# A change to a kernel

A Trainium2 kernel in raw Bass. Each change is traced through the code before it is run; then its result is given, and at the end why.

## The inputs

The reference program's inputs, by name, type and shape:

~~~text
L0_attn_x: float32 [8, 256, 256]
L0_attn_Wq: float32 [256, 2048]
L0_attn_bq: float32 [2048]
L0_attn_Wk: float32 [256, 512]
L0_attn_bk: float32 [512]
L0_attn_Wv: float32 [256, 512]
L0_attn_bv: float32 [512]
L0_attn_Wo: float32 [2048, 256]
L0_attn_bo: float32 [256]
L0_ffn_router_w: float32 [64, 256]
L0_ffn_w1: float32 [64, 96, 256]
L0_ffn_v1: float32 [64, 96, 256]
L0_ffn_w2: float32 [64, 96, 256]
~~~

## The kernel

This version passes the check below. Parts that the changes do not touch are left out, as marked.

~~~python
import concourse.bass as bass
from concourse import mybir
from contextlib import ExitStack, contextmanager
import numpy as np
B, S, D = 8, 256, 256
P = 128
T = B * S
TILES = T // P
KD = D // P
H, DH, KV = 16, 128, 4
G = H // KV
E, TOPK, F, C = 64, 8, 96, 32
EG = 4
GROUPS = E // EG
ROW = D + E
BLOCKS = 4
BT = T // BLOCKS
EPS = 1e-5
SCALE = 1.0 / float(np.sqrt(DH))
LOWEST = -3.0e38
STEPS = 16
WORK_PER_BLOCK = KV * (G + 1) + KD + STEPS + 4 + 2
CHUNK = 256
CHUNKS = T // CHUNK
HALF = GROUPS // 2
SPLITS = KD + 2 + 2
class Tally:
    def __init__(self, sem):
        self.sem, self.fixed, self.turn = sem, 0, None
    def add(self, n=1):
        self.fixed += n
        return self.now()
    def now(self, back=0):
        value = self.fixed - back
        return value if self.turn is None else self.turn + value
@contextmanager
def turns(engine, count, rates):
    with engine.Fori(0, count) as i:
        before = [t.fixed for t, _ in rates]
        for t, per in rates:
            t.turn = i * per
        yield i
        for (t, per), was in zip(rates, before):
            assert t.fixed - was == per, (t.fixed - was, per)
    for t, per in rates:
        t.fixed += per * (count - 1)
        t.turn = None
def macaron_kernel(nc, x_in, wq_in, bq_in, wk_in, bk_in, wv_in, bv_in, wo_in, bo_in, router_in, up_in, down_in, out):
    f32, f32r, i32, u32 = mybir.dt.float32, mybir.dt.float32r, mybir.dt.int32, mybir.dt.uint32
    ALU, ACT, AX = mybir.AluOpType, mybir.ActivationFunctionType, mybir.AxisListType
    ds = bass.ds
    table = nc.dram_tensor("token_table", (T + 1, ROW), f32).ap()
    ctx = ExitStack()
    with ctx:
        def sem(name):
            return ctx.enter_context(nc.semaphore(name))
        def sb(stack, name, shape, dt=f32):
            return stack.enter_context(nc.sbuf_tensor(name, shape, dt))
# ... lines 59 to 71 left out
        slot_token = sb(ctx, "slot_token", [P, GROUPS])
        slot_index = sb(ctx, "slot_index", [P, GROUPS], u32)
        slot_weight = sb(ctx, "slot_weight", [P, GROUPS])
        held_token = sb(ctx, "held_token", [P, GROUPS])
# ... lines 76 to 94 stand in the diff
                    xnT = sb(router, "xnT", [P, 2, 2, KD, P])
                    logits = sb(router, "logits", [P, TILES, E])
                    top8 = sb(router, "top8", [P, TILES, 8])
                    struck = sb(router, "struck", [P, TILES, E])
                    chosen = sb(router, "chosen", [P, TILES // 2, 2, E])
                    expw = sb(router, "expw", [P, TILES, E])
                    wsum = sb(router, "wsum", [P, 2, TILES])
                    key_i32 = sb(router, "key_i32", [P, T // 2], i32)
                    key_of_column = sb(router, "key_of_column", [P, T // 2])
                    keys = sb(router, "keys", [P, T // 2])
# ... lines 105 to 110 stand in the diff
                    slotsT = sb(experts, "slotsT", [P, 2, KD, P])
                    gate = sb(experts, "gate", [P, 2, F])
                    hidden = sb(experts, "hidden", [P, 2, F])
                    hiddenT = sb(experts, "hiddenT", [F, 2, P])
# ... lines 115 to 120 stand in the diff
            q = [sb(attention, f"q_{n}", [P, 2, G, BT], f32r) for n in ("hi", "lo")]
            k = [sb(attention, f"k_{n}", [P, 2, BT], f32r) for n in ("hi", "lo")]
            v = [sb(attention, f"v_{n}", [P, 4, KV * DH], f32r) for n in ("hi", "lo")]
            probs = sb(attention, "probs", [P, 2, 4, S])
            probsT = [sb(attention, f"probsT_{n}", [P, 2, 2, S], f32r) for n in ("hi", "lo")]
            o = [sb(attention, f"o_{n}", [P, 2, 2, S], f32r) for n in ("hi", "lo")]
# ... lines 127 to 129 left out
            rowinv = sb(attention, "rowinv", [P, 2, 4])
        bank = [ctx.enter_context(nc.psum_tensor(f"bank{n}", [P, 512], f32)) for n in range(8)]
# ... lines 132 to 139 stand in the diff
        key_raw = sem("key_raw")
        key_ready = sem("key_ready")
        setup_link = sem("setup_link")
# ... lines 143 to 146 left out
        xn_ready = sem("xn_ready")
# ... lines 148 to 150 left out
        logits_ready = sem("logits_ready")
        top8_ready = sem("top8_ready")
        shifted = sem("shifted")
        exps = sem("exps")
# ... lines 155 to 160 stand in the diff
        slot_raw = sem("slot_raw")
# ... lines 162 to 169 stand in the diff
        gate_ready = sem("gate_ready")
        hidden_ready = sem("hidden_ready")
        hiddenT_raw = sem("hiddenT_raw")
        hiddenT_ready = sem("hiddenT_ready")
        down_done = sem("down_done")
# ... lines 175 to 180 left out
        sum_link = [sem(f"sum_link{n}") for n in range(2)]
# ... lines 182 to 190 left out
        work_ready = sem("work_ready")
# ... lines 192 to 199 left out
        probsT_taken = sem("probsT_taken")
        y_raw = sem("y_raw")
# ... lines 202 to 207 stand in the diff
                       + [("q", g, 0) for g in range(G)])
        def fills(n, last):
            if last and n >= 12:
                return []
            kv = (n // 4 + 1) % KV
            r = n % 4
            more = [("k", 0, kv), ("q", 0, kv)] if r == 0 else [("q", r, kv)]
            if n == 11 and not last:
                more += [("xT", h, 0) for h in range(KD)]
            tile = {14: 0, 15: 1, 0: 2, 16: 2, 1: 3}.get(n)
            if tile is not None:
                more.append(("v", tile, 0))
            return more
        block = ctx.enter_context(nc.Block())
        @block.sync
        def _(sp):
            for n in range(4):
                sp.dma_start(x[:, 4 * n:4 * n + 4, :],
# ... lines 226 to 244 stand in the diff
                    for half in range(2):
                        sp.dma_start(rows[half, :, 2 * n:2 * n + 2, 0:D],
                                     xn[:, 4 * n + half:4 * n + half + 3:2, :]).then_inc(table_written, 16)
                sp.wait_ge(weights_ready, weights_seen.add())
# ... lines 249 to 268 stand in the diff
                sp.wait_ge(x_final, final_seen.add())
                sp.dma_start(out[2 * n * P:2 * (n + 1) * P, :].rearrange("(a p) d -> p a d", p=P),
                             x[:, 2 * n:2 * n + 2, :]).then_inc(out_stored, 16)
            sp.wait_ge(out_stored, 16 * (TILES // 2))
        @block.gpsimd
        def _(pool):
            nc.gpsimd.memset(ident[:], 0.0).then_inc(setup_link, 1)
            nc.gpsimd.iota(token_i32[:], pattern=[[1, CHUNK]], base=0, channel_multiplier=0).then_inc(setup_link, 1)
            nc.gpsimd.memset(zero_row[:], 0.0).then_inc(setup_link, 1)
            pool.wait_ge(setup_link, 3)
# ... lines 279 to 282 left out
            pool.dma_start(table[T:T + 1, :], zero_row[0:1, :]).then_inc(zero_stored, 16)
            raw, tops, exp_seen = Tally(key_raw), Tally(top8_ready), Tally(exps)
            masks, inv, slot_seen = Tally(chosen_ready), Tally(winv_ready), Tally(slot_ready)
            written = Tally(table_written)
            moved, weighed = Tally(slotsT_raw), Tally(weight_ready)
            def expert_layer():
                for half in range(2):
                    nc.gpsimd.iota(key_i32[64 * half:64 * half + 64, :], pattern=[[-1, 4], [-1024, 2], [-8, P]],
                                    base=T - 4 * half, channel_multiplier=0).then_inc(key_raw, 1)
                    pool.wait_ge(key_raw, raw.add())
                nc.gpsimd.tensor_copy(key_of_column[:], key_i32[:]).then_inc(key_ready, 1)
                pool.wait_ge(top8_ready, tops.add())
                nc.gpsimd.tensor_tensor(expw[:], logits[:], top8[:, :, 0:1].to_broadcast([P, TILES, E]),
                                        ALU.subtract).then_inc(shifted, 1)
                pool.wait_ge(chosen_ready, masks.add())
                pool.wait_ge(exps, exp_seen.add())
# ... lines 299 to 304 stand in the diff
                pool.wait_ge(slot_ready, slot_seen.add(2))
                pool.wait_ge(table_written, written.add(160))
                pool.wait_ge(zero_stored, 16)
                nc.gpsimd.memset(sumT[:], 0.0).then_inc(sumT_zeroed, 1)
                for g in range(GROUPS):
                    if g >= 4:
                        pool.wait_ge(slotsT_raw, moved.add())
                        pool.wait_ge(weight_ready, weighed.add())
                    nc.gpsimd.indirect_dma_start(
                        out=slots[:, g % 4, :], out_offset=None, in_=table[:, :],
                        in_offset=bass.IndirectOffsetOnAxis(ap=slot_index[:, g:g + 1], axis=0),
# ... lines 316 to 349 stand in the diff
        def _(act):
            xnT_seen, logits_seen, shift_seen = Tally(xnT_raw), Tally(logits_raw), Tally(shifted)
            sT_seen, up_seen, hT_seen, down_seen = Tally(slotsT_raw), Tally(up_done), Tally(hiddenT_raw), Tally(down_done)
            weight_seen, vars_seen = Tally(weight_ready), Tally(var_ready)
# ... lines 354 to 356 left out
            def slot_step(s, parity, nxt, cur, prev):
                if prev:
                    act.wait_ge(hiddenT_raw, hT_seen.add())
                    nc.scalar.copy(hiddenT[:, 1 - parity, :], bank[5 - parity][0:F, 0:P]).then_inc(hiddenT_ready, 1)
                if nxt:
                    act.wait_ge(slotsT_raw, sT_seen.add())
                    nc.scalar.copy(slotsT[:, 1 - parity, :, :].rearrange("p k t -> p (k t)"),
                                   bank[1 - parity][:, 0:KD * P]).then_inc(slotsT_ready, 1)
                if cur:
                    act.wait_ge(up_done, up_seen.add())
                    nc.scalar.activation(gate[:, parity, :], bank[2 + parity][:, 0:F], ACT.Silu).then_inc(gate_ready, 1)
                if prev:
                    act.wait_ge(weight_ready, weight_seen.add())
                    act.wait_ge(down_done, down_seen.add())
                    nc.scalar.activation(y_parts[:, ds(s - 1, 1), 0, :].rearrange("p a d -> p (a d)"), bank[7 - parity][:, 0:D],
                                         ACT.Identity, scale=slot_weight[:, ds(s - 1, 1)]).then_inc(y_high, 1)
            def expert_layer(layer):
                deviations()
                with turns(nc.scalar, 4, [(xnT_seen, 2), (logits_seen, 1)]) as i:
                    for pair in range(2):
                        act.wait_ge(xnT_raw, xnT_seen.add())
                        nc.scalar.copy(xnT[:, pair].rearrange("p t k c -> p (t k c)"), bank[pair][:]).then_inc(xnT_ready, 1)
                    act.wait_ge(logits_raw, logits_seen.add())
                    nc.scalar.copy(logits[:, ds(i * 4, 4), :].rearrange("p t e -> p (t e)"),
                                   bank[2][:, 0:4 * E]).then_inc(logits_ready, 1)
                act.wait_ge(shifted, shift_seen.add())
                nc.scalar.activation(expw[:], expw[:], ACT.Exp).then_inc(exps, 1)
                act.wait_ge(slotsT_raw, sT_seen.add())
                nc.scalar.copy(slotsT[:, 0, :, :].rearrange("p k t -> p (k t)"), bank[0][:, 0:KD * P]).then_inc(slotsT_ready, 1)
                slot_step(0, 0, True, True, False)
                with turns(nc.scalar, 3, [(hT_seen, 4), (sT_seen, 4), (up_seen, 4), (weight_seen, 4), (down_seen, 4)]) as i:
                    for u in range(4):
# ... lines 389 to 394 stand in the diff
                with nc.scalar.Fori(0, CHUNKS) as c:
                    with nc.scalar.If(most >= c * CHUNK):
                        act.wait_ge(onehot_free[layer], 2 + c * 2 + 2)
# ... lines 398 to 403 stand in the diff
            uses = [0]
            def take_high(dst, bias=None):
                act.wait_ge(work_ready, work_seen.add())
                src = work_ps[uses[0] % 2]
                uses[0] += 1
                src = src[:] if dst.ndim == 2 else src[:].rearrange("p (h s) -> p h s", h=2)
                if bias is None:
                    nc.scalar.copy(dst, src).then_inc(work_high, 1)
                else:
                    nc.scalar.activation(dst, src, ACT.Identity, bias=bias).then_inc(work_high, 1)
# ... lines 414 to 432 left out
            def step(n, last=False):
# ... lines 434 to 438 left out
                jobs = fills(n, last)
                for head in range(2):
                    if not (last and n == 15):
                        exps_of(n + 1, head)
                    if head == 0 and jobs:
                        take_fill(*jobs.pop(0))
                if n == STEPS:
                    output()
                for job in jobs:
                    take_fill(*job)
# ... lines 449 to 454 stand in the diff
            for job in first_fills:
                take_fill(*job)
# ... lines 457 to 468 left out
        def _(dve):
            linked = Tally(link)
            def tie(ins):
                ins.then_inc(link, 1)
                dve.wait_ge(link, linked.add())
            nc.vector.sem_inc(down_free, 2)
            tie(nc.vector.memset(quadrant[:], 0.0))
            for j in range(EG):
# ... lines 477 to 487 stand in the diff
                for a in range(TILES):
                    if first and a % 4 == 0:
                        dve.wait_ge(x_loaded[a // 4], 16)
                    last = nc.vector.bn_stats(stats[:, a, :], x[:, a, :])
                tie(last)
# ... lines 493 to 507 left out
            def slot_step(s, parity, u, cur, prev):
                if cur:
                    dve.wait_ge(gathered[u], arrived[u].add(16))
                    tie(nc.vector.tensor_tensor(weight4[:, parity, :], slots[:, u, ds(s + D, EG, step=GROUPS)],
                                                quadrant[:], ALU.mult))
                    nc.vector.tensor_reduce(slot_weight[:, ds(s, 1)], weight4[:, parity, :], AX.X, ALU.add).then_inc(weight_ready, 1)
                    dve.wait_ge(gate_ready, gates_seen.add())
                    nc.vector.tensor_tensor(hidden[:, parity, :], gate[:, parity, :], bank[2 + parity][:, F:2 * F],
                                            ALU.mult).then_inc(hidden_ready, 1)
                if prev:
                    dve.wait_ge(y_high, high_seen.add())
                    nc.vector.scalar_tensor_tensor(
                        y_parts[:, ds(s - 1, 1), 1, :].rearrange("p a d -> p (a d)"), bank[7 - parity][:, 0:D],
                        slot_weight[:, ds(s - 1, 1)],
                        y_parts[:, ds(s - 1, 1), 0, :].rearrange("p a d -> p (a d)").bitcast(f32),
                        ALU.mult, ALU.subtract).then_inc(down_free, 1)
            def expert_layer(layer):
                first = layer == 0
                layer_norm_stats(first)
                for a in range(TILES):
                    nc.vector.tensor_scalar(xn[:, a, :], x[:, a, :], mean[:, a:a + 1], rstd[:, a:a + 1],
                                            ALU.subtract, ALU.mult).then_inc(xn_ready, 1)
                for a in range(TILES):
                    if a % 4 == 0:
                        dve.wait_ge(logits_ready, logits_seen.add())
                    last = nc.vector.max(top8[:, a, :], logits[:, a, :])
                last.then_inc(top8_ready, 1)
                dve.wait_ge(top8_ready, 1 if first else 2)
                for a in range(TILES):
                    last = nc.vector.match_replace(struck[:, a, :], top8[:, a, :], logits[:, a, :], LOWEST)
                tie(last)
                nc.vector.tensor_scalar(chosen[:].rearrange("p i h e -> p h i e"),
                                        struck[:].rearrange("p (h i) e -> p h i e", h=2), 0.99 * LOWEST, None,
                                        ALU.is_lt).then_inc(chosen_ready, 1)
                dve.wait_ge(key_ready, key_seen.add())
                for n in range(2):
                    dve.wait_ge(chosenT_raw, pairs_seen.add())
                    last = nc.vector.tensor_tensor(keys[:, 512 * n:512 * n + 512], bank[n][:],
                                                   key_of_column[:, 512 * n:512 * n + 512], ALU.mult)
                tie(last)
                for n in range(C // 8):
# ... lines 549 to 557 stand in the diff
                tie(nc.vector.tensor_copy(merged[:, C:2 * C], best[E:P, :]))
                for n in range(C // 8):
                    last = nc.vector.max(first_keys(n), merged[:])
                    if n < C // 8 - 1:
                        tie(last)
                        tie(nc.vector.match_replace(merged[:], first_keys(n), merged[:], -1.0))
                last.then_inc(first_ready, 1)
                dve.wait_ge(slot_raw, slot_seen.add())
                for dst in (slot_token, slot_index):
                    nc.vector.tensor_scalar(dst[:], bank[4][:, 0:GROUPS], -1.0, float(T), ALU.mult, ALU.add).then_inc(slot_ready, 1)
                dve.wait_ge(slot_ready, 2 * layer + 2)
                tie(nc.vector.scalar_tensor_tensor(held_token[:], slot_token[:], float(T), slot_token[:], ALU.is_lt, ALU.mult))
                nc.vector.tensor_reduce(last_token[:, 0:1], held_token[:], AX.X, ALU.max).then_inc(last_token_ready, 1)
                slot_step(0, 0, 0, True, False)
                dve.wait_ge(last_token_raw, layer + 1)
                tie(nc.vector.reduce_max(last_token[0:1, 1:2], bank[5][0:1, 0:P], AX.X))
                nc.vector.tensor_copy(limit[:], last_token[0:1, 1:2]).then_inc(limit_ready, 1)
                with turns(nc.vector, 3, [(linked, 4), (gates_seen, 4), (high_seen, 4)] + [(t, 16) for t in arrived]) as i:
                    for u in range(4):
                        slot_step(i * 4 + 1 + u, (1 + u) % 2, (1 + u) % 4, True, True)
                for s in range(13, GROUPS + 1):
                    slot_step(s, s % 2, s % 4, s < GROUPS, True)
                dve.wait_ge(limit_ready, layer + 1)
# ... lines 581 to 586 stand in the diff
                                onehot[:, half, :, :], token_of_column[:].unsqueeze(1).to_broadcast([P, HALF, CHUNK]),
                                slot_token[:, HALF * half:HALF * half + HALF].unsqueeze(2).to_broadcast([P, HALF, CHUNK]),
                                ALU.is_equal).then_inc(onehot_ready[layer], 1)
# ... lines 590 to 596 stand in the diff
                    nc.vector.tensor_tensor(xa, xa, bank[n][:], ALU.add).then_inc(x_final, 1)
                dve.wait_ge(x_final, TILES // 2 * (layer + 1))
            def first_keys(n):
                return slot_keys[:, 8 * n:8 * n + 8]
            expert_layer(0)
            dve.wait_ge(small_loaded, 80)
            nc.vector.tensor_scalar(bq[:], bq[:], SCALE, None, ALU.mult).then_inc(bq_scaled, 1)
            dve.wait_ge(bq_scaled, 1)
            high_work, pT_high = Tally(work_high), Tally(probsT_high)
            scores_seen, exp_seen, y_seen = Tally(scores_ready), Tally(exp_ready), Tally(y_ready)
# ... lines 607 to 613 left out
            def take_low(hi, lo, bias=None):
                dve.wait_ge(work_high, high_work.add())
                src = work_ps[uses[0] % 2]
                uses[0] += 1
                src = src[:] if hi.ndim == 2 else src[:].rearrange("p (h s) -> p h s", h=2)
                if bias is None:
                    nc.vector.tensor_tensor(lo, src, hi.bitcast(f32), ALU.subtract).then_inc(work_taken, 1)
                else:
                    nc.vector.scalar_tensor_tensor(lo, src, bias, hi.bitcast(f32), ALU.add, ALU.subtract).then_inc(work_taken, 1)
# ... lines 623 to 635 left out
            def normalise_probs(n):
                dve.wait_ge(exp_ready, exp_seen.add(4))
# ... lines 638 to 648 left out
            def step(n, i=None, last=False):
# ... lines 650 to 652 left out
                for head in range(2):
                    dve.wait_ge(probsT_high, pT_high.add())
                    nc.vector.tensor_tensor(probsT[1][:, head].rearrange("p c s -> p (c s)"), probsT_ps[head][:],
                                            probsT[0][:, head].rearrange("p c s -> p (c s)").bitcast(f32),
                                            ALU.subtract).then_inc(probsT_taken, 1)
                jobs = fills(n, last)
# ... lines 659 to 662 left out
                for job in jobs:
                    take_fill(*job)
                if n == 9 and not last:
                    normalise_tokens(i)
                take_low(*[t[:, n % 2, :, :] for t in o], bv[:, kv:kv + 1])
# ... lines 668 to 674 stand in the diff
            maxima(0)
            normalise_probs(0)
            step(0)
            with turns(nc.vector, BLOCKS - 1, [(linked, 16), (high_work, WORK_PER_BLOCK - 2), (pT_high, 32),
# ... lines 679 to 684 left out
            dve.wait_ge(work_taken, len(first_fills) + BLOCKS * WORK_PER_BLOCK - (1 + G) - KD - 2)
            nc.vector.sem_inc(attention_done, 1)
            expert_layer(1)
        @block.tensor
        def _(pe):
            mm = nc.tensor.matmul
# ... lines 691 to 697 stand in the diff
                pe.wait_ge(gathered[u], arrived[u].add(16))
                for kd in range(KD):
# ... lines 700 to 706 stand in the diff
                if nxt:
# ... lines 708 to 726 stand in the diff
                    for pair in range(2):
                        pe.wait_ge(xn_ready, xn_seen.add(2))
                        for t in range(2):
                            for kd in range(KD):
# ... lines 731 to 734 left out
                    for pair in range(2):
                        pe.wait_ge(xnT_ready, xnT_seen.add())
                        if pair == 0 and logits_taken.now() > 0:
                            pe.wait_ge(logits_ready, logits_taken.now())
# ... lines 739 to 751 left out
                for j in range(EG):
                    last = mm(bank[4][32 * j:32 * j + 32, 0:GROUPS], slot_keys[:], ident[0:E, GROUPS * j:GROUPS * j + GROUPS],
                              start=True, stop=True, tile_position=(0, 32 * j))
# ... lines 755 to 761 stand in the diff
                pe.wait_ge(down_free, free_seen.now() + 2)
                pe.wait_ge(limit_ready, layer + 1)
                most = nc.tensor.value_load(limit[0:1, 0:1], min_val=0, max_val=T)
                with nc.tensor.Fori(0, CHUNKS) as c:
                    with nc.tensor.If(most >= c * CHUNK):
                        pe.wait_ge(sum_free[layer], c + 1)
                        for half in range(2):
                            pe.wait_ge(onehot_ready[layer], c * 2 + half + 1)
# ... lines 770 to 776 left out
                            last.then_inc(onehot_free[layer], 1)
                pe.wait_ge(sumT_ready, layer + 1)
# ... lines 779 to 789 left out
            exp_seen, scored, uses = Tally(exp_ready), [False], [0]
            issued = Tally(work_taken)
            last_use = {}
            def work(*needed):
                back = min([1] + [uses[0] - last_use[what] for what in needed])
                if issued.turn is not None or issued.fixed > back:
                    pe.wait_ge(work_taken, issued.now(back=back))
# ... lines 797 to 803 left out
            def on_chip(what):
                pe.wait_ge(work_taken, issued.now(back=uses[0] - last_use[what]))
            def project(what, n, kv, *needed):
# ... lines 807 to 817 left out
                last.then_inc(work_ready, 1)
                last_use[(what, n) if what in "qv" else what] = uses[0]
            def scores(n):
# ... lines 821 to 823 left out
                for head in range(2):
                    if scored[0]:
                        pe.wait_ge(exp_ready, exp_seen.add(2))
# ... lines 827 to 859 left out
            def step(n, last=False):
# ... lines 861 to 866 left out
                jobs = fills(n, last)
# ... lines 868 to 877 left out
                for c in range(2):
                    product = three(ps[:].rearrange("p (h s) -> p h s", h=2), [a[:, 2 * bb + c, kv * DH:kv * DH + DH] for a in v],
                                    [a[:, :, c, :] for a in probsT], c == 0, c == 1)
                product.then_inc(work_ready, 1)
# ... lines 882 to 892 stand in the diff
                for n in range(1, STEPS + 1):
# ... lines 894 to 923 left out
~~~

## The check

Each version is built for the chip and then run in the instruction-level simulator with its race detector on. The run must end, and the outputs must be finite and agree with the reference within bounds. A version can fail by a data race, a semaphore race, a deadlock, NaN or inf, wrong values, a read of memory that it has not written, or a refusal by the build. The simulator fills memory that was never written with NaN and refuses most reads of bytes that still belong to an earlier tile.

## Change 1, to the kernel above

~~~diff
--- before.py
+++ after.py
@@ -76,19 +76,26 @@
         last_token = sb(ctx, "last_token", [P, 2])
         limit = sb(ctx, "limit", [1, 1], i32)
         zero_row = sb(ctx, "zero_row", [1, ROW])
+        UP, DOWN = EG * KD * 2 * F, EG * D
+        def homes(stack, name, count):
+            ups, downs = sb(stack, f"up_{name}", [P, count, UP]), sb(stack, f"down_{name}", [F, count, DOWN])
+            return [(ups[:, n, :].rearrange("p (j k f) -> p j k f", j=EG, k=KD), downs[:, n, :].rearrange("f (j d) -> f j d", j=EG),
+                     sem(f"loaded_{name}{n}")) for n in range(count)]
+        with ExitStack() as lent:
+            homes_q = homes(lent, "q", 4)
         wq = [sb(ctx, f"wq_{n}", [P, KD, H * DH], f32r) for n in ("hi", "lo")]
         wk = [sb(ctx, f"wk_{n}", [P, KD, KV * DH], f32r) for n in ("hi", "lo")]
         wv = [sb(ctx, f"wv_{n}", [P, KD, KV * DH], f32r) for n in ("hi", "lo")]
+        with ExitStack() as lent:
+            homes_o = homes(lent, "o", 3)
         wo = [sb(ctx, f"wo_{n}", [P, H, D], f32r) for n in ("hi", "lo")]
         moe = ExitStack()
         with moe:
-            piece = sb(moe, "piece", [P, 2048])
-            down_w = sb(moe, "down_w", [F, 2, EG, D])
             with ExitStack() as ring:
-                up_w = sb(ring, "up_w", [P, 4, EG, KD, 2 * F])
+                homes_r = homes(ring, "r", 3)
             with ExitStack() as ring:
                 onehot = sb(ring, "onehot", [P, 2, HALF, CHUNK], f32r)
-                sb(ring, "up_w_rest", [P, 2048])
+                sb(ring, "rest_of_homes", [P, 3 * (UP + DOWN) - 2 * HALF * CHUNK])
                 router = ExitStack()
                 with router:
                     xn = sb(router, "xn", [P, TILES, D])
@@ -105,6 +112,7 @@
                     best = sb(router, "best", [P, C])
                     merged = sb(router, "merged", [E, 2 * C])
                     slot_keys = sb(router, "slot_keys", [E, C])
+                    pieces = [sb(router, f"piece{n}", [P, 2048]) for n in range(3)]
                 experts = ExitStack()
                 with experts:
                     slots = sb(experts, "slots", [P, 4, ROW])
@@ -115,6 +123,7 @@
                     weight4 = sb(experts, "weight4", [P, 2, EG])
                     y_parts = sb(experts, "y_parts", [P, GROUPS, 2, D], f32r)
                     sumT = sb(experts, "sumT", [P, KD, T])
+                    wo_piece = sb(experts, "wo_piece", [P, 2048])
         with ExitStack() as attention:
             xn4 = sb(attention, "xn4", [P, 4, D])
             xT = [sb(attention, f"xT_{n}", [P, KD, BT], f32r) for n in ("hi", "lo")]
@@ -132,8 +141,8 @@
         scores_ps, probsT_ps, work_ps, out_ps = bank[0:2], bank[2:4], bank[4:6], bank[6:8]
         x_loaded = [sem(f"x_loaded{n}") for n in range(4)]
         small_loaded = sem("small_loaded")
-        piece_loaded = sem("piece_loaded")
-        piece_high = sem("piece_high")
+        piece_loaded = [sem(f"piece_loaded{n}") for n in range(5)]
+        weights_high = sem("weights_high")
         weights_split = sem("weights_split")
         bq_scaled = sem("bq_scaled")
         constants = sem("constants")
@@ -155,6 +164,7 @@
         chosen_ready = sem("chosen_ready")
         masked = sem("masked")
         winv_ready = sem("winv_ready")
+        wsum_ready = sem("wsum_ready")
         weights_ready = sem("weights_ready")
         chosenT_raw = sem("chosenT_raw")
         first_ready = sem("first_ready")
@@ -162,8 +172,6 @@
         slot_ready = sem("slot_ready")
         table_written = sem("table_written")
         gathered = [sem(f"gathered{n}") for n in range(4)]
-        up_loaded = [sem(f"up_loaded{n}") for n in range(4)]
-        down_loaded = [sem(f"down_loaded{n}") for n in range(2)]
         slotsT_raw = sem("slotsT_raw")
         slotsT_ready = sem("slotsT_ready")
         up_done = sem("up_done")
@@ -202,6 +210,22 @@
         yT_ready = sem("yT_ready")
         y_ready = sem("y_ready")
         attention_done = sem("attention_done")
+        layer_homes = [homes_r + homes_o, homes_q + homes_r + homes_o]
+        def home(layer, g):
+            places = layer_homes[layer]
+            return places[g % len(places)]
+        def loads_before(layer, g):
+            place = home(layer, g)[2]
+            return sum(home(l, n)[2] is place for l in range(2) for n in range(GROUPS) if (l, n) <= (layer, g))
+        def halves(t, n):
+            return [w[:, n * H // 2:(n + 1) * H // 2, :] for w in t]
+        splits = [(pieces[kd][:], wq_in[kd * P:kd * P + P, :], [(pieces[kd][:], *[w[:, kd, :] for w in wq])], SCALE) for kd in range(KD)]
+        both = pieces[2][:].rearrange("p (w k n) -> p w k n", w=2, k=KD)
+        splits.append((None, None, [(both[:, n], *[w[:] for w in t]) for n, t in enumerate((wk, wv))], 1.0))
+        wide = wo_piece[:].rearrange("p (h d) -> p h d", d=D)
+        for n in range(2):
+            splits.append((wide, wo_in[n * T // 2:(n + 1) * T // 2, :].rearrange("(h p) d -> p h d", p=P),
+                           [(wide, *halves(wo, n))], 1.0))
         def place(n):
             return n // 4 % KV, n % 4 // 2, n % 2
         first_fills = ([("xT", h, 0) for h in range(KD)] + [("v", t, 0) for t in range(2)] + [("k", 0, 0)]
@@ -226,19 +250,16 @@
                              x_in[512 * n:512 * n + 512, :].rearrange("(a p) d -> p a d", p=P)).then_inc(x_loaded[n], 16)
             for dst, src in ((router_w, router_in), (bq, bq_in), (bk, bk_in), (bv, bv_in), (bo, bo_in)):
                 sp.dma_start(dst[:], src).then_inc(small_loaded, 16)
-            xn_seen, weights_seen = Tally(xn_ready), Tally(weights_ready)
-            ups_seen, downs_seen = Tally(up_done), Tally(down_done)
-            def load_up(g, slot):
-                sp.dma_start(up_w[:, slot, :, :, :], up_in[ds(g * P, P), :].rearrange(
-                    "p (j k f) -> p j k f", j=EG, k=KD)).then_inc(up_loaded[slot], 16)
-            def load_down(g, slot):
-                sp.dma_start(down_w[:, slot, :, :], down_in[ds(g * F, F), :].rearrange(
-                    "f (j d) -> f j d", j=EG)).then_inc(down_loaded[slot], 16)
-            def expert_layer():
-                for g in range(4):
-                    load_up(g, g)
-                for g in range(2):
-                    load_down(g, g)
+            for n in range(KD):
+                sp.dma_start(splits[n][0], splits[n][1]).then_inc(piece_loaded[n], 16)
+            for n, src in enumerate((wk_in, wv_in)):
+                sp.dma_start(both[:, n], src.rearrange("(k p) n -> p k n", p=P)).then_inc(piece_loaded[2], 16)
+            xn_seen, weights_seen, downs_seen = Tally(xn_ready), Tally(weights_ready), Tally(down_done)
+            def load(layer, g):
+                up_home, down_home, loaded = home(layer, g)
+                sp.dma_start(up_home, up_in[g * P:g * P + P, :].rearrange("p (j k f) -> p j k f", j=EG, k=KD)).then_inc(loaded, 16)
+                sp.dma_start(down_home, down_in[g * F:g * F + F, :].rearrange("f (j d) -> f j d", j=EG)).then_inc(loaded, 16)
+            def expert_layer(layer):
                 rows = table[0:T, :].rearrange("(h p b) e -> h p b e", h=2, p=P)
                 for n in range(4):
                     sp.wait_ge(xn_ready, xn_seen.add(4))
@@ -249,20 +270,26 @@
                 for half in range(2):
                     sp.dma_start(rows[half, :, :, D:ROW],
                                  expw[:, half:TILES:2, :]).then_inc(table_written, 16)
-                with turns(sp, 3, [(ups_seen, 4), (downs_seen, 4)]) as i:
-                    for u in range(4):
-                        sp.wait_ge(up_done, ups_seen.add())
-                        load_up(i * 4 + u + 4, u)
-                        sp.wait_ge(down_done, downs_seen.add())
-                        load_down(i * 4 + u + 2, u % 2)
-                ups_seen.add(4)
-                for u in range(2):
+                ahead = len(layer_homes[layer])
+                for g in range(ahead, GROUPS):
                     sp.wait_ge(down_done, downs_seen.add())
-                    load_down(14 + u, u)
-                downs_seen.add(2)
-            expert_layer()
+                    load(layer, g)
+                downs_seen.add(ahead)
+            for g in range(len(layer_homes[0])):
+                load(0, g)
+            expert_layer(0)
+            sp.wait_ge(down_done, downs_seen.now())
+            sp.dma_start(splits[3][0], splits[3][1]).then_inc(piece_loaded[3], 16)
+            sp.wait_ge(weights_split, 5)
+            sp.dma_start(splits[4][0], splits[4][1]).then_inc(piece_loaded[4], 16)
+            sp.wait_ge(work_ready, len(first_fills) + len(fills(0, False)) + 1 + (BLOCKS - 1) * (WORK_PER_BLOCK - 2)
+                       + sum(len(fills(n, True)) + 1 for n in range(1, 11)) + len(fills(11, True)))
+            for g in range(len(homes_q)):
+                load(1, g)
             sp.wait_ge(attention_done, 1)
-            expert_layer()
+            for g in range(len(homes_q), len(layer_homes[1])):
+                load(1, g)
+            expert_layer(1)
             final_seen = Tally(x_final)
             final_seen.add(TILES // 2)
             for n in range(TILES // 2):
@@ -299,6 +326,8 @@
                 nc.gpsimd.tensor_tensor(
                     expw[:].rearrange("p (h i) e -> p h i e", h=2), expw[:].rearrange("p (h i) e -> p h i e", h=2),
                     chosen[:].rearrange("p i h e -> p h i e"), ALU.mult).then_inc(masked, 1)
+                pool.wait_ge(masked, masks.now())
+                nc.gpsimd.tensor_reduce(wsum[:, 0, :], expw[:], AX.X, ALU.add).then_inc(wsum_ready, 1)
                 pool.wait_ge(winv_ready, inv.add())
                 nc.gpsimd.tensor_tensor(expw[:], expw[:], wsum[:, 1, :].unsqueeze(2).to_broadcast([P, TILES, E]),
                                         ALU.mult).then_inc(weights_ready, 1)
@@ -316,34 +345,19 @@
                     ).then_inc(gathered[g % 4], 16)
                 moved.add(4)
                 weighed.add(4)
+            def split_low(n):
+                for m, (whole, hi, lo) in enumerate(splits[n][2]):
+                    pool.wait_ge(weights_high, sum(len(p[2]) for p in splits[:n]) + m + 1)
+                    if splits[n][3] == 1.0:
+                        nc.gpsimd.tensor_tensor(lo, whole, hi.bitcast(f32), ALU.subtract).then_inc(weights_split, 1)
+                    else:
+                        nc.gpsimd.scalar_tensor_tensor(lo, whole, splits[n][3], hi.bitcast(f32), ALU.mult,
+                                                       ALU.subtract).then_inc(weights_split, 1)
+            for n in range(3):
+                split_low(n)
             expert_layer()
-            half_wo = H // 2
-            jobs = [[(piece[:], wq_in[kd * P:kd * P + P, :], [w[:, kd, :] for w in wq], SCALE)] for kd in range(KD)]
-            jobs += [[(piece[:, 1024 * n:1024 * n + 1024].rearrange("p (k n) -> p k n", k=KD),
-                       src.rearrange("(k p) n -> p k n", p=P), [w[:] for w in parts], None)
-                      for n, (src, parts) in enumerate(((wk_in, wk), (wv_in, wv)))]]
-            jobs += [[(piece[:].rearrange("p (h d) -> p h d", d=D),
-                       wo_in[n * half_wo * DH:(n + 1) * half_wo * DH, :].rearrange("(h p) d -> p h d", p=P),
-                       [w[:, n * half_wo:(n + 1) * half_wo, :] for w in wo], None)] for n in range(2)]
-            loads, scaled, parts_done = Tally(piece_loaded), Tally(setup_link), 0
-            scaled.add(3)
-            for job in jobs:
-                if parts_done:
-                    pool.wait_ge(weights_split, parts_done)
-                for dst, src, _, _ in job:
-                    pool.dma_start(dst, src).then_inc(piece_loaded, 16)
-                    loads.add(16)
-                pool.wait_ge(piece_loaded, loads.now())
-                for whole, _, _, scale in job:
-                    if scale is not None:
-                        nc.gpsimd.tensor_scalar(whole, whole, scale, None, ALU.mult).then_inc(setup_link, 1)
-                        pool.wait_ge(setup_link, scaled.add())
-                for whole, _, (hi, lo), _ in job:
-                    nc.gpsimd.tensor_copy(hi, whole).then_inc(piece_high, 1)
-                pool.wait_ge(piece_high, parts_done + len(job))
-                for whole, _, (hi, lo), _ in job:
-                    nc.gpsimd.tensor_tensor(lo, whole, hi.bitcast(f32), ALU.subtract).then_inc(weights_split, 1)
-                parts_done += len(job)
+            for n in range(3, 5):
+                split_low(n)
             pool.wait_ge(attention_done, 1)
             expert_layer()
         @block.scalar
@@ -389,6 +403,8 @@
                         slot_step(i * 4 + 1 + u, (1 + u) % 2, True, True, True)
                 for s in range(13, GROUPS + 1):
                     slot_step(s, s % 2, s < GROUPS - 1, s < GROUPS, True)
+                if layer == 0:
+                    split_high(3)
                 act.wait_ge(limit_ready, layer + 1)
                 act.wait_ge(sumT_zeroed, layer + 1)
                 most = nc.scalar.value_load(limit[0:1, 0:1], min_val=0, max_val=T)
@@ -398,6 +414,12 @@
                         nc.scalar.copy(sumT[:, :, ds(c * CHUNK, CHUNK)],
                                        bank[0][:].rearrange("p (k t) -> p k t", k=KD)).then_inc(sum_free[layer], 1)
                 nc.scalar.drain().then_inc(sumT_ready, 1)
+            def split_high(n):
+                act.wait_ge(piece_loaded[n], 16 * (2 if splits[n][0] is None else 1))
+                for whole, hi, _ in splits[n][2]:
+                    nc.scalar.activation(hi, whole, ACT.Copy, scale=splits[n][3]).then_inc(weights_high, 1)
+            for n in range(3):
+                split_high(n)
             expert_layer(0)
             work_seen, pT_seen = Tally(work_ready), Tally(probsT_raw)
             scores_seen, max_seen, y_seen = Tally(scores_ready), Tally(negmax_ready), Tally(y_raw)
@@ -449,6 +471,7 @@
                 take_high(o[0][:, n % 2, :, :], bv[:, kv:kv + 1])
                 if n == STEPS:
                     uses[0] += 2
+            split_high(4)
             act.wait_ge(small_loaded, 80)
             act.wait_ge(bq_scaled, 1)
             deviations()
@@ -477,11 +500,12 @@
                 last = nc.vector.memset(quadrant[32 * j:32 * j + 32, j:j + 1], 1.0)
             tie(last)
             logits_seen, key_seen, pairs_seen = Tally(logits_ready), Tally(key_ready), Tally(chosenT_raw)
-            masked_seen, slot_seen, gates_seen = Tally(masked), Tally(slot_raw), Tally(gate_ready)
+            slot_seen, gates_seen = Tally(slot_raw), Tally(gate_ready)
             high_seen, sums_seen = Tally(y_high), Tally(sums_raw)
             for layer in range(2):
                 nc.vector.sem_inc(onehot_free[layer], 2)
                 nc.vector.sem_inc(sum_free[layer], 1)
+                nc.vector.sem_inc(sum_link[layer], 1)
             arrived = [Tally(s) for s in gathered]
             roots_seen = Tally(root_ready)
             def layer_norm_stats(first):
@@ -549,9 +573,8 @@
                     tie(nc.vector.max(best[:, 8 * n:8 * n + 8], keys[:]))
                     if n < C // 8 - 1:
                         tie(nc.vector.match_replace(keys[:], best[:, 8 * n:8 * n + 8], keys[:], -1.0))
-                    if n == 1:
-                        dve.wait_ge(masked, masked_seen.add())
-                        tie(nc.vector.tensor_reduce(wsum[:, 0, :], expw[:], AX.X, ALU.add))
+                    if n == 2:
+                        dve.wait_ge(wsum_ready, layer + 1)
                         tie(nc.vector.reciprocal(wsum[:, 1, :], wsum[:, 0, :]))
                         nc.vector.tensor_scalar(wsum[:, 1, :], wsum[:, 1, :], 0.5, None, ALU.mult).then_inc(winv_ready, 1)
                 nc.vector.tensor_copy(merged[:, 0:C], best[0:E, :])
@@ -581,6 +604,7 @@
                 most = nc.vector.value_load(limit[0:1, 0:1], min_val=0, max_val=T)
                 with nc.vector.Fori(0, CHUNKS) as c:
                     with nc.vector.If(most >= c * CHUNK):
+                        dve.wait_ge(sum_link[layer], c + 1)
                         for half in range(2):
                             dve.wait_ge(onehot_free[layer], c * 2 + half + 1)
                             nc.vector.tensor_tensor(
@@ -590,7 +614,6 @@
                         dve.wait_ge(onehot_ready[layer], c * 2 + 2)
                         nc.vector.tensor_scalar(slot_token[:], slot_token[:], -float(CHUNK), None,
                                                 ALU.add).then_inc(sum_link[layer], 1)
-                        dve.wait_ge(sum_link[layer], c + 1)
                 for n in range(TILES // 2):
                     dve.wait_ge(sums_raw, sums_seen.add())
                     xa = x[:, 2 * n:2 * n + 2, :].rearrange("p a d -> p (a d)")
@@ -668,7 +691,7 @@
                 if n == STEPS:
                     output(i)
             layer_norm_stats(False)
-            dve.wait_ge(weights_split, SPLITS)
+            dve.wait_ge(weights_split, SPLITS - 2)
             normalise_tokens(0)
             for job in first_fills:
                 take_fill(*job)
@@ -691,7 +714,6 @@
             xn_seen, xnT_seen, logits_taken = Tally(xn_ready), Tally(xnT_ready), Tally(logits_ready)
             chosen_seen, keys_seen = Tally(chosen_ready), Tally(first_ready)
             arrived = [Tally(s) for s in gathered]
-            up_in_seen, down_in_seen = [Tally(s) for s in up_loaded], [Tally(s) for s in down_loaded]
             sT_seen, hidden_seen, hT_seen = Tally(slotsT_ready), Tally(hidden_ready), Tally(hiddenT_ready)
             free_seen = Tally(down_free)
             def transpose_slots(s, parity, u):
@@ -700,7 +722,7 @@
                     last = nc.tensor.transpose(bank[parity][:, kd * P:kd * P + P],
                                                slots[:, u, kd * P:kd * P + P], ident[:])
                 last.then_inc(slotsT_raw, 1)
-            def slot_step(s, parity, nxt, cur, prev):
+            def slot_step(layer, s, parity, nxt, cur, prev):
                 if prev:
                     pe.wait_ge(hidden_ready, hidden_seen.add())
                     nc.tensor.transpose(bank[5 - parity][0:F, 0:P], hidden[:, 1 - parity, :], ident[:]).then_inc(hiddenT_raw, 1)
@@ -708,19 +730,20 @@
                     transpose_slots(s + 1, 1 - parity, (s + 1) % 4)
                 if cur:
                     pe.wait_ge(slotsT_ready, sT_seen.add())
-                    pe.wait_ge(up_loaded[s % 4], up_in_seen[s % 4].add(16))
+                    up_home, _, loaded = home(layer, s)
+                    pe.wait_ge(loaded, 32 * loads_before(layer, s))
                     for kd in range(KD):
                         for j in range(EG):
                             last = mm(bank[2 + parity][32 * j:32 * j + 32, 0:2 * F], slotsT[:, parity, kd, 32 * j:32 * j + 32],
-                                      up_w[:, s % 4, j, kd, :], start=kd == 0, stop=kd == KD - 1, tile_position=(0, 32 * j))
+                                      up_home[:, j, kd, :], start=kd == 0, stop=kd == KD - 1, tile_position=(0, 32 * j))
                     last.then_inc(up_done, 1)
                 if prev:
                     pe.wait_ge(hiddenT_ready, hT_seen.add())
-                    pe.wait_ge(down_loaded[1 - parity], down_in_seen[1 - parity].add(16))
+                    down_home = home(layer, s - 1)[1]
                     pe.wait_ge(down_free, free_seen.add())
                     for j in range(EG):
                         last = mm(bank[7 - parity][32 * j:32 * j + 32, 0:D], hiddenT[:, 1 - parity, 32 * j:32 * j + 32],
-                                  down_w[:, 1 - parity, j, :], start=True, stop=True, tile_position=(0, 32 * j))
+                                  down_home[:, j, :], start=True, stop=True, tile_position=(0, 32 * j))
                     last.then_inc(down_done, 1)
             def expert_layer(layer):
                 for n in range(4):
@@ -755,7 +778,7 @@
                 last.then_inc(slot_raw, 1)
                 transpose_slots(0, 0, 0)
                 for s in range(GROUPS + 1):
-                    slot_step(s, s % 2, s < GROUPS - 1, s < GROUPS, s > 0)
+                    slot_step(layer, s, s % 2, s < GROUPS - 1, s < GROUPS, s > 0)
                     if s == 0:
                         pe.wait_ge(last_token_ready, layer + 1)
                         nc.tensor.transpose(bank[5][0:1, 0:P], last_token[:, 0:1], ident[:]).then_inc(last_token_raw, 1)
@@ -882,11 +905,12 @@
                 last_use["o"] = uses[0]
                 if n == STEPS:
                     output()
-            pe.wait_ge(weights_split, SPLITS)
+            pe.wait_ge(weights_split, SPLITS - 2)
             pe.wait_ge(xn4_ready, xn4_seen.add())
             for n, job in enumerate(first_fills):
                 project(*job, *(["xT"] if n == KD else []))
             scores(0)
+            pe.wait_ge(weights_split, SPLITS)
             step(0)
             with turns(nc.tensor, BLOCKS - 1, [(issued, WORK_PER_BLOCK), (xn4_seen, 1), (pT_taken, 32), (probs_seen, 16),
                                                (exp_seen, 64), (yT_seen, KD)]):
~~~

### Trace

1. Hunks in order.
   - Allocation: `homes_q` is lent under wq/wk and `homes_o` under wo; `homes_r` replaces `up_w`, `down_w` and `piece`; `pieces` go in router and `wo_piece` in experts.
   - Semaphores: `piece_loaded[5]`, `weights_high`, `wsum_ready` and one `loaded_*` per home are new.
   - Tables: `layer_homes`, `loads_before`, `splits`.
   - SP: piece loads come first, `load` refills homes, and early layer-1 loads follow a `work_ready` wait.
   - Pool: it computes the wsum reduce and `split_low`. ACT: `split_high`.
   - DVE: wsum moves to n == 2, the `sum_link` wait moves to the loop head, and the weights wait becomes `SPLITS - 2`.
   - PE: it reads the homes, and has split waits of 4 and then 6.

2. Lent bytes. UP = 1536 and DOWN = 1024 words, so one home is 10240 B. `homes_q` is 40960 B: exactly wq (32768) plus wk (8192). `homes_o` is 30720 B, inside wo's 32768. `homes_r` is 30720 B; onehot takes 16384 and `rest_of_homes` 14336, which also makes 30720. wv is touched by no home.

3. Space.
   - Router: 16384 + 4096 (xnT) + 4096 + 512 + 3·4096 + 128 + 3·4096 + 128 + 256 + 128 = 50304, plus pieces 24576 = 74880. With the ring this is 105600.
   - wq, wk, wv and wo total 81920, and x is 16384. Sum: 203904.
   - Usable is about 212992, leaving 9088 for the constants. Named ones are zero_row 1280, ident 512, router_w 512, two 256-wide rows 2048, bo 8, stats 384, and small ones under 800: about 5.5 KB.
   - Lines 59 to 71 are left out, so the last 3.5 KB or so cannot be proved, but no printed name exceeds it.

4. Do refills overwrite a home in use? Layer 0 has six homes. `load(0, 6)` waits for down_done 1, which is group 0's last read; its up matmuls come earlier on PE and complete in order. g = 15 waits for 10, and group 9 is its predecessor (9 % 6 = 3 = 15 % 6). `downs_seen.add(6)` gives 16. Layer 1 has ten homes: g = 10 waits for 17 and g = 15 for 22. All match.

5. Do the load counts match? Each load gives 32. homes_r[0] serves g = 0, 6, 12 in layer 0, so the waits are 32, 64, 96; in layer 1, g = 4 waits for 128 and g = 14 goes to index 4 again, 160. The two DMAs sharing a semaphore are waited for at the full sum, so partial engine increments cannot deceive PE. `is` compares the same semaphore object in both lists.

6. Early loads over wq/wk. first_fills has 2+2+1+4 = 9. fills(0) has k, q, v = 3, plus 1. Fills for n = 1..16 total 26, plus 16 products = 42 = WORK_PER_BLOCK - 2; three blocks make 126. In the last block n = 1..10 gives 13+10 = 23, then fills(11, True) is one q. The wait is 9+4+126+23+1 = 163. Later fills are empty, so that q projection is the last reader of wq, and wk's last reader is n = 8. `step` takes jobs before the o product on ACT; PE shows `jobs` ahead of the product too. The Trainium skill states that matmuls complete in program order, which closes this.

7. homes_o loads in layer 1 follow `attention_done`. DVE raises it after the last output, which needs y_ready, produced behind PE's wo matmuls. homes_r, under xn4, xT and q, is released by the same count.

8. Splits. piece_loaded[2] collects two DMAs, and ACT waits for 32 because `splits[2][0]` is None. weights_high runs 1, 2, 3, 4, 5, 6, and Pool's sums give the same numbers. weights_split reaches 4 after wq/wk/wv, and 5 after wo's first half. SP's wait for 5 before refilling `wo_piece` covers Pool's read, and ACT's read was before Pool's. Shapes: `both[:, n]` is [128,2,512], and wide is [128,8,256] against half of wo. Both operands are SBUF, so Pool touches no PSUM. low = whole·SCALE − hi agrees with hi from Copy with scale. The skill does not list scalar_tensor_tensor or a free-axis reduce for GpSimd; neither is shown illegal.

9. Does `split_high(3)` overwrite live homes_o? piece_loaded[3] is issued after down_done 16, when PE has finished every home. ACT reaches it after its own steps, so there is no cycle: PE's down 16 needs only earlier ACT work. Pool reaches `split_low(3)` after its gathers, and ACT reaches `split_high(4)` after layer 0, so 5 is met.

10. Pieces against experts. Relative offsets: pieces 50304 to 74880; sumT 42528 to 58912; wo_piece 58912 to 67104. Pool zeroes sumT after its own splits and its weights_high waits. SP's wo_piece load lies behind weights_ready and down_done, both after Pool's reads.

11. wo_piece against attention, the sharpest question. From the common base it is 89632 to 97824. Attention: xn4 4096, xT to 12288, q to 45056, k to 53248, v to 69632, probs to 77824, probsT to 86016, o to 94208. DVE and PE now start at weights_split 4, while Pool may still read wo_piece. First fills, probs and probsT lie below 89632. o overlaps, but its first write needs work_ready from a product in `step(0)`, behind `pe.wait_ge(weights_split, SPLITS)`. That line closes o.

12. Beyond 94208 are three left-out lines and rowinv. Row maxima and rowinv are written before `step(0)`, so small tensors directly after o would collide with Pool's read. The output stage (`y_raw`, `yT_ready`) needs a transposed [P, KD, BT] buffer of 4096 B; placed after o it ends at 98304, past 97824. The placement is unseen.

13. wsum. Pool waits for masked 1 (then 2), reduces, and raises wsum_ready; DVE waits for layer+1, takes the reciprocal and raises winv_ready, then Pool multiplies. No cycle arises: Pool needs nothing from DVE in between.

14. sum_link. Seed 1; c = 0 waits for 1; c = 1 waits for 2, which is the shift of c = 0; c = 7 waits for 8. onehot reads see the shifted slot_token. The last shift's `sum_link` increment is unwaited in its layer, but slot_token is next written after many later DVE link waits.

15. Weighing: counts, refills and overlays agree. The riskiest new access is Pool's late read of `wo_piece` under attention's buffers, closed for o by PE's wait for SPLITS before `step(0)`. Left-out declarations at 94208 and the constants' size are the remaining doubt. The forecast is that the version passes.

Verdict before the run: it passes the check (chance of passing: 75 in 100).

### Result

The version was refused by the build.

~~~text
ValueError: I-211: Engine Pool is invalid for TensorScalarPtr instruction. Must be DVE. A scalar_tensor_tensor runs only on the Vector engine (DVE), and the compiler refuses the program. Use nc.vector.scalar_tensor_tensor
  line 945, in kernel: macaron_kernel(nc, *args, result)
  line 300, in macaron_kernel: @block.gpsimd
  line 357, in _: split_low(n)
  line 354, in split_low: nc.gpsimd.scalar_tensor_tensor(lo, whole, splits[n][3], hi.bitcast(f32), ALU.mult,
~~~

## Trying a fix

The message refuses a Pool instruction, named TensorScalarPtr: `scalar_tensor_tensor` may run only on DVE. Its line 354 is the `else` branch of `split_low`, which the change added, reached from line 357 in the loop over `range(3)`. For n = 0 the split carries `SCALE`, not 1.0, so the first call is refused; n = 1 would be too. Splits 2 to 4 carry 1.0 and use `tensor_tensor`. No other printed Pool line issues the refused form. A repair must form whole·SCALE − hi with operations Pool accepts. The removed code shows them: `tensor_scalar` in place, a wait on `setup_link`, then the subtraction. Scaling must follow ACT's read, which `weights_high` guarantees. Moving the work to DVE would instead give up Pool's share of the splitting.

~~~diff
--- before.py
+++ after.py
@@ -346,12 +346,13 @@
                 moved.add(4)
                 weighed.add(4)
+            scaled = Tally(setup_link)
+            scaled.add(3)
             def split_low(n):
                 for m, (whole, hi, lo) in enumerate(splits[n][2]):
                     pool.wait_ge(weights_high, sum(len(p[2]) for p in splits[:n]) + m + 1)
-                    if splits[n][3] == 1.0:
-                        nc.gpsimd.tensor_tensor(lo, whole, hi.bitcast(f32), ALU.subtract).then_inc(weights_split, 1)
-                    else:
-                        nc.gpsimd.scalar_tensor_tensor(lo, whole, splits[n][3], hi.bitcast(f32), ALU.mult,
-                                                       ALU.subtract).then_inc(weights_split, 1)
+                    if splits[n][3] != 1.0:
+                        nc.gpsimd.tensor_scalar(whole, whole, splits[n][3], None, ALU.mult).then_inc(setup_link, 1)
+                        pool.wait_ge(setup_link, scaled.add())
+                    nc.gpsimd.tensor_tensor(lo, whole, hi.bitcast(f32), ALU.subtract).then_inc(weights_split, 1)
             for n in range(3):
                 split_low(n)
~~~

The refused call is gone, and both replacements ran on Pool before the change. `setup_link` stands at 3, so the two scalings wait for 4 and 5; `weights_split` keeps its counts, and no bytes are added. The in-place write follows ACT's read through `weights_high`. The refusal hid all later lines: Pool's free-axis `tensor_reduce` could be refused too, and left-out attention tensors after `o` may collide with `wo_piece`. Passing is somewhat likelier than not. Chance of passing: 58 in 100.

The patched version was refused by the build.

~~~text
AssertionError: assertion failed: (engine == EngineType::DVE &&
matches!(axis, AxisListType::X | AxisListType::XY | AxisListType::XYZ |
AxisListType::XYZW)) ||
(engine == EngineType::Pool &&
matches!(axis, AxisListType::C | AxisListType::XYZWC))
  line 946, in kernel: macaron_kernel(nc, *args, result)
  line 300, in macaron_kernel: @block.gpsimd
  line 359, in _: expert_layer()
  line 330, in expert_layer: nc.gpsimd.tensor_reduce(wsum[:, 0, :], expw[:], AX.X, ALU.add).then_inc(wsum_ready, 1)
~~~

### A second try, on top of the first

The first fault is gone: lines 354 and 357 no longer appear, and the build now passes the three splits and stops in Pool's `expert_layer()`, called at line 359. A second fault, hidden by the first, shows. The assertion allows `tensor_reduce` on DVE for axes X to XYZW, and on Pool only for C or XYZWC. Line 330, added by the change, asks Pool for `AX.X`, in the sum of `expw` over E into `wsum[:, 0, :]`. No other printed Pool line reduces. As a `tensor_reduce` over X, that sum has to run on DVE, after the masking. The patch places it at n == 2, behind a wait for `masked` at `layer + 1`, and `tie` orders it before the reciprocal. `wsum_ready` and Pool's wait for `masked` served only the refused line, so they go.

~~~diff
--- before.py
+++ after.py
@@ -165,5 +165,4 @@
         masked = sem("masked")
         winv_ready = sem("winv_ready")
-        wsum_ready = sem("wsum_ready")
         weights_ready = sem("weights_ready")
         chosenT_raw = sem("chosenT_raw")
@@ -327,6 +326,4 @@
                     expw[:].rearrange("p (h i) e -> p h i e", h=2), expw[:].rearrange("p (h i) e -> p h i e", h=2),
                     chosen[:].rearrange("p i h e -> p h i e"), ALU.mult).then_inc(masked, 1)
-                pool.wait_ge(masked, masks.now())
-                nc.gpsimd.tensor_reduce(wsum[:, 0, :], expw[:], AX.X, ALU.add).then_inc(wsum_ready, 1)
                 pool.wait_ge(winv_ready, inv.add())
                 nc.gpsimd.tensor_tensor(expw[:], expw[:], wsum[:, 1, :].unsqueeze(2).to_broadcast([P, TILES, E]),
@@ -576,5 +573,6 @@
                         tie(nc.vector.match_replace(keys[:], best[:, 8 * n:8 * n + 8], keys[:], -1.0))
                     if n == 2:
-                        dve.wait_ge(wsum_ready, layer + 1)
+                        dve.wait_ge(masked, layer + 1)
+                        tie(nc.vector.tensor_reduce(wsum[:, 0, :], expw[:], AX.X, ALU.add))
                         tie(nc.vector.reciprocal(wsum[:, 1, :], wsum[:, 0, :]))
                         nc.vector.tensor_scalar(wsum[:, 1, :], wsum[:, 1, :], 0.5, None, ALU.mult).then_inc(winv_ready, 1)
~~~

DVE accepts axis X, and this form of the sum ran there before the change. `masked` rises once a layer, so the waits are 1 and 2; Pool's next write of `expw` still waits for `winv_ready`, which follows DVE's read. The extra `link` count lies outside every `turns` loop. The ACT, DVE and PE blocks have not yet been built, and left-out tensors after `o` may meet `wo_piece`; passing remains likelier than not. Chance of passing: 69 in 100.

The patched version passed the check.

The run confirms that Pool accepts the unfused scaling and that DVE accepts the sum; `wo_piece` and the left-out attention tensors bring no failure in the simulator, but the patched version was not run on a chip. The two patches together cure both refusals. The second gives up the change's move of the `wsum` reduction to Pool; Pool's share of the splitting stays.

## Why change 1 failed

Two rules of engine legality decide the case, and the build states both: a fused scalar-and-tensor operation belongs to DVE, and Pool's reduction accepts axes of its own, the free axis X not among them. Semaphore values and buffer sizes play no part.

Before the change, Pool scaled, copied and subtracted wq in three separate instructions, and the sum over E stood on `nc.vector`. These choices kept both pairings out of the program.

On a chip. The build refuses this version, so no program exists and nothing reaches a chip.

The trace in hindsight. Step 8 went wrong. It reached both instructions and passed them with "neither is shown illegal". That takes the lack of a printed prohibition for permission, and both turned out to be refused. The step checked operand memory, shapes and arithmetic, but left the pair of instruction and engine unproved.

The printed code gave a warning. The removed Pool code spelled the same work as separate operations, and every printed `scalar_tensor_tensor` of the passing kernel was on `nc.vector`, as was every printed `tensor_reduce`. Both Pool calls were therefore new pairings. The Trainium skill, in its GPSIMD Engine Reference, also sends a reduction along the free dimension to VectorE and one along the partition dimension to GPSIMD. That is evidence of risk, not yet the rule.

Step 13 followed only the semaphores around Pool's new reduce and left its legality open.

The byte sums of steps 2, 10 and 11, the 203904 of step 3, the home counts of steps 4 and 5, and the 163 of step 6 recount correctly.

To carry over. When a change moves work to another engine or fuses it, check each new pairing of instruction and engine, and the axis of a reduction too.
